# A change to a kernel

A Trainium2 kernel in Tile for eight cores. Each change is traced through the code before it is run; then its result is given, and at the end why.

## The inputs

From the reference program:

~~~python
kernel_name = 'mk_macaron_d1_jaxref_r8_c641a3'
~~~

The reference program's inputs, by name, type and shape, before any split over the cores:

~~~text
L0_attn_x: bfloat16 [4, 1024, 128]
L0_attn_gamma: bfloat16 [128]
L0_attn_w_q: bfloat16 [128, 1024]
L0_attn_w_kv: bfloat16 [128, 2048]
L0_attn_null_kv: bfloat16 [16, 4, 64]
L0_attn_q_scale: bfloat16 [64]
L0_attn_k_scale: bfloat16 [64]
L0_attn_w_out: bfloat16 [1024, 128]
L0_ffn_Wc: bfloat16 [128, 32, 4]
L0_ffn_bc: bfloat16 [32, 4]
L0_ffn_W1: bfloat16 [32, 4, 128, 32]
L0_ffn_b1: bfloat16 [32, 4, 32]
L0_ffn_W2: bfloat16 [32, 4, 128, 32]
L0_ffn_b2: bfloat16 [32, 4, 128]
~~~

## The kernel

This version passes the check below. Parts that the changes do not touch are left out, as marked.

~~~python
import contextlib
import math
import ml_dtypes
import numpy as np
import concourse.bass as bass
from concourse import mybir
from concourse.libnrt import PhysicalAddress, get_dma_mask_from_physical, logical_to_physical_core_id
from concourse.kernels.custom_comms.operand import DstId, remote_transfer
from concourse.kernels.custom_comms.subchip_allgather import NODE, plan
from concourse.masks import make_identity
A = mybir.AluOpType
F = mybir.ActivationFunctionType
AX = mybir.AxisListType
BF = mybir.dt.bfloat16
FP = mybir.dt.float32
NPBF = ml_dtypes.bfloat16
HEADS, DH, N, D = 16, 64, 1024, 128
SLOTS, PAIRS = 8, 4
KR = DH + 6
# ... lines 20 to 28 left out
def _slopes():
    start = 2.0 ** (-(2.0 ** (-(math.log2(HEADS) - 3.0))))
    return np.array([start * start**i for i in range(HEADS)], dtype=np.float32).astype(np.float64)
def _split3(v):
    hi = v.astype(NPBF)
    r = v - hi.astype(np.float64)
    mid = r.astype(NPBF)
    lo = (r - mid.astype(np.float64)).astype(NPBF)
    return np.stack([hi, mid, lo], axis=-1)
# ... lines 38 to 43 stand in the diff
    tab = np.zeros((2, 128, C_END), NPBF)
    p = np.arange(128)
    for h in range(2):
        aug = np.ones((128, PAIRS, 8, 2, 2, 6), NPBF)
        for s in range(SLOTS):
            for u in range(8):
                pos = _split3(sl[2 * s + h] * (128.0 * u + p))
                aug[:, s // 2, u, 0, s % 2, 3:6] = pos
                aug[:, s // 2, u, 1, s % 2, 0:3] = -pos
        tab[h, :, :AUG] = aug.reshape(128, AUG)
        tab[h, :, C_MASK:C_M16] = np.where(p[:, None] > p[None, :], NEG, 0.0).astype(NPBF)
        row = np.arange(128)
        tab[h, :, C_M16:C_SEL] = ((row[:, None] // 2) % 16 == np.arange(16)[None]).astype(NPBF)
        for k in range(2):
            for s in range(SLOTS):
                r = k * 8 + s
                tab[h, r, C_SEL:C_NUL] = ((row // 32 == s // 2) & (row // 16 % 2 == s % 2) & (row % 2 == k)).astype(NPBF)
                tab[h, r, C_NUL : C_NUL + 3] = 1.0
                tab[h, r, C_LM + s % 2] = 1.0
# ... lines 63 to 83 stand in the diff
        for arm in tc.SwitchCoreId([mybir.EngineType.Pool], n=NODE):
            me = plan(2, arm.node_id_4 & 1)[arm.pa.phys]
            tr = []
            for par, w in enumerate(me.writes):
                pa = PhysicalAddress.from_phys(w.dst)
                src, dst = sends(me.rank, par)
                tr.append(
                    remote_transfer(
                        dst_ids=[DstId(rid=pa.rid, pnc=pa.pnc)],
# ... lines 93 to 95 left out
                        dst=dst,
# ... lines 97 to 100 left out
def _send_to_first(tc, nc, x, obuf):
    with tc.collective(replica_groups=GROUPS, shared_outs=[obuf[:]], sems=1, stream="o") as cc:
        (sem,) = cc.sems
        for arm in tc.SwitchCoreId([mybir.EngineType.Pool], n=NODE):
# ... lines 105 to 110 left out
            cc.remote_dma_fused(
                [
                    remote_transfer(
# ... lines 114 to 117 left out
                        dst=obuf[rank].rearrange("(t p) d -> p t d", p=128),
# ... lines 119 to 124 left out
def kernel(tc, ins, outs):
# ... lines 126 to 138 left out
    ):
# ... lines 140 to 154 left out
        ident = cst.tile([128, 128], BF, name="ident")
# ... lines 156 to 162 left out
        tie = cst.tile([128, 512], BF, name="tie")
# ... lines 164 to 176 left out
        KA = cst.tile([128, 2, N], BF, name="KA")
        QA = cst.tile([128, 2, N], BF, name="QA")
# ... lines 179 to 181 left out
        with tc.psum_pool(name="psw", bufs=1) as psw:
            pw = psw.tile([128, 4, 128], BF, name="pw")
            for e in range(4):
                nc.tensor.transpose(pw[:, e, :], w2l[:, e * 128 : (e + 1) * 128], ident[:])
            nc.scalar.copy(w2t[:], pw[:].rearrange("p e d -> p (e d)"))
        with tc.collective(replica_groups=GROUPS, shared_outs=[w1[:], w2[:]], sems=2, stream="w") as cc:
            s1, s2 = cc.sems
            n1 = cc.remote_dma_broadcast_einops(w1[:], w1l[:], remote_sem=s1, repeat="R p f -> S p R f")
            n2 = cc.remote_dma_broadcast_einops(w2[:], w2t[:], remote_sem=s2, repeat="R p f -> S p R f")
# ... lines 191 to 194 left out
        def head_cols(ap2):
            return ap2.rearrange("c (s t d) -> c s t d", t=2, d=DH)[:, :, bass.ds(half, 1), :].rearrange("c s o d -> c s (o d)")
        wkq = cst.tile([128, 2, 512], BF, name="wkq")
        wv = cst.tile([128, 512], BF, name="wv")
        for t, src in (
            (wkq[:, 0], ins["L0_attn_w_kv"][:, 0:1024]),
            (wkq[:, 1], ins["L0_attn_w_q"][:, :]),
            (wv[:], ins["L0_attn_w_kv"][:, 1024:2048]),
        ):
            nc.sync.dma_start(out=t.rearrange("c (s d) -> c s d", d=DH), in_=head_cols(src))
        gam = cst.tile([128, 1], BF, name="gam")
# ... lines 206 to 214 stand in the diff
        for l in range(2):
            for i, nm in enumerate(("q", "k")):
                nc.sync.dma_start(
                    out=qs[64 * l : 64 * l + 64, i : i + 1], in_=ins[f"L0_attn_{nm}_scale"].rearrange("(d o) -> d o", o=1)
                )
        nkv = cst.tile([16, 2, DH], BF, name="nkv")
        nv = ins["L0_attn_null_kv"].rearrange("(s t) (k c) d -> k t s (c d)", t=2, c=2)
        for k in range(2):
            nc.sync.dma_start(
                out=nkv[8 * k : 8 * k + 8].rearrange("s c d -> s (c d)"),
                in_=nv[k, bass.ds(half, 1)].rearrange("o s f -> (o s) f"),
            )
        wo = cst.tile([128, PAIRS, 128], BF, name="wo")
        wov = ins["L0_attn_w_out"].rearrange("(p l t d) m -> l t d p m", l=2, t=2, d=DH)
        for l in range(2):
            nc.sync.dma_start(
                out=wo[64 * l : 64 * l + 64],
                in_=wov[l, bass.ds(half, 1)].rearrange("o d p m -> (o d) p m"),
            )
        for t in (KA, QA):
            nc.sync.dma_start(out=t[64:128].rearrange("p s n -> p (s n)"), in_=zer_dr[:])
        def consts():
            nc.gpsimd.tensor_copy(gamf[:], gam[:])
            nc.gpsimd.memset(NK[:], 0.0)
            nc.gpsimd.memset(pn[:], 0.0)
            nc.gpsimd.memset(ones[:], 1.0)
# ... lines 241 to 247 stand in the diff
            nc.gpsimd.tensor_tensor(c8d[:], qsf[:, 0:1], qsf[:, 1:2], op=A.mult)
            nc.gpsimd.tensor_scalar(c8d[:], c8d[:], 8.0, None, op0=A.mult)
            nc.gpsimd.tensor_copy(c8[0:64], c8d[0:64])
            nsq = cst.tile([16, DH], FP, name="nsq")
            nc.gpsimd.tensor_tensor(nsq[:], nkv[:, 0], nkv[:, 0], op=A.mult)
            nss = cst.tile([16, 1], FP, name="nss")
            w = DH // 2
            while w:
                o = nsq[:, 0:w] if w > 1 else nss[:]
                nc.gpsimd.tensor_tensor(o, nsq[:, 0:w], nsq[:, w : 2 * w], op=A.add)
                w //= 2
            nc.gpsimd.tensor_scalar_max(nss[:], nss[:], 1e-24)
            nmh = cst.tile([16, 1], FP, name="nmh")
            nc.gpsimd.memset(nmh[:], -0.5)
            nc.gpsimd.tensor_tensor(nss[:], nss[:], nmh[:], op=A.pow)
            ntok = cst.tile([16, KR], BF, name="ntok")
            nc.gpsimd.tensor_scalar(ntok[:, 0:DH], nkv[:, 0], nss[:, 0:1], None, op0=A.mult)
            nc.gpsimd.tensor_copy(ntok[:, DH:KR], tab[0:16, C_NUL:C_LM])
            nlm = cst.tile([16, 2], FP, name="nlm")
            nc.gpsimd.tensor_scalar(nlm[:], tab[0:16, C_LM:C_S2], nss[:, 0:1], None, op0=A.mult)
            ntd = cst.tile([16, 2, DH], BF, name="ntd")
            for l in range(2):
                nc.gpsimd.tensor_scalar(ntd[:, l], nkv[:, 0], nlm[:, l : l + 1], None, op0=A.mult)
            nvb = cst.tile([16, DH + 1], BF, name="nvb")
            nc.gpsimd.memset(nvb[:], 1.0)
            nc.gpsimd.tensor_copy(nvb[:, 0:DH], nkv[:, 1])
            bk = bankP([128, 16], BF)
            nc.tensor.transpose(bk[0:KR, :], ntok[:], ident[0:16, 0:16])
            nc.vector.tensor_copy(NK[0:KR, :], bk[0:KR, :])
            bk = bankP([128, 16], BF)
            nc.tensor.transpose(bk[:], ntd[:].rearrange("r l d -> r (l d)"), ident[0:16, 0:16])
            nc.vector.tensor_copy(NKD[:], bk[:])
            bk = bankP([128, DH + 1])
            nc.tensor.matmul(bk[:], lhsT=tab[0:16, C_SEL:C_NUL], rhs=nvb[:], start=True, stop=True)
            vb = cst.tile([128, DH + 1], BF, name="vb")
            nc.vector.tensor_copy(vb[:], bk[:])
            nc.gpsimd.tensor_tensor(
                VN[:].rearrange("r l t d -> r (l t) d"),
                vb[:].unsqueeze(1).broadcast_to((128, 16, DH + 1)),
                tab[:, C_M16:C_SEL].unsqueeze(2).broadcast_to((128, 16, DH + 1)),
                op=A.mult,
            )
# ... lines 290 to 295 stand in the diff
        pn = cst.tile([128, PAIRS, 128], BF, name="pn")
        PNT = cst.tile([128, PAIRS, 128], BF, name="PNT")
        c8 = cst.tile([128, 1], FP, name="c8")
        ones = cst.tile([128, 1], BF, name="ones")
        gamf = cst.tile([128, 1], FP, name="gamf")
        def ffn_banks(ps):
            return [
                lambda shape, dt=FP, tag=tag, n=n: ps.tile(shape, dt, tag=tag, name="b" + tag, bufs=n)
                for tag, n in (("A", 4), ("O", 2), ("P", 2))
            ]
        bankA = bankO = bankP = None
        def layernorm(x, name, twice):
            st = wrk.tile([128, 4, nc.vector.BN_STATS_DIM], FP, name=name + "st")
            mv = wrk.tile([128, 4, 2], FP, name=name + "mv")
# ... lines 310 to 312 left out
            r = wrk.tile([128, 4], FP, name=name + "r")
            if twice:
                nc.scalar.activation(r[:], mv[:, :, 1], F.Ln, scale=1.0 + EPS, bias=epst[:, 1:2])
            else:
                nc.scalar.activation(r[:], mv[:, :, 1], F.Ln, bias=epst[:, 0:1])
            nc.scalar.activation(r[:], r[:], F.Exp, scale=-0.5)
            xh = wrk.tile([128, 4, 128], BF, name=name + "xh")
            for t in range(4):
                nc.vector.tensor_scalar(
                    xh[:, t, :], x[:, t, :], mv[:, t, 0:1], r[:, t : t + 1], op0=A.subtract, op1=A.mult
                )
            return xh
        def transpose4(src, bank):
            for t in range(4):
                nc.tensor.transpose(bank[:, t, :], src[:, t, :], ident[:])
        def ffn(x, out, name):
# ... lines 329 to 338 left out
            for h in range(2):
                c = slice(256 * h, 256 * h + 256)
                nc.tensor.matmul(
# ... lines 342 to 346 left out
                    skip_group_check=True,
# ... lines 348 to 366 left out
            for t in range(4):
                for g in range(4):
                    nc.tensor.matmul(
# ... lines 370 to 374 left out
                        tile_position=(32 * g, 0),
                    )
            for g in range(4):
                eng = nc.vector.tensor_copy if g % 2 == 0 else nc.scalar.copy
                eng(pt2[:, :, 4 * g : 4 * g + 4].rearrange("d e t -> d t e"), gk[g][:])
            rps = wrk.tile([128, 16, 128], BF, name=name + "rps")
            for q in range(4):
                bk = bankA([128, 8, 4, 16])
                nc.tensor.matmul(
# ... lines 384 to 388 left out
                    skip_group_check=True,
                )
                for e in range(8):
                    ee = 8 * q + e
                    nc.tensor.matmul(
# ... lines 394 to 398 left out
                        skip_group_check=True,
# ... lines 400 to 407 left out
            for q in range(4):
# ... lines 409 to 418 left out
                eng = nc.vector.tensor_copy if q % 2 == 0 else nc.scalar.copy
# ... lines 420 to 424 left out
            for h in range(4):
# ... lines 426 to 428 left out
                eng = nc.vector.tensor_copy if h % 2 == 0 else nc.scalar.copy
# ... lines 430 to 435 left out
            for t in range(4):
                for g in range(4):
                    nc.tensor.matmul(
# ... lines 439 to 443 left out
                        tile_position=(0, 32 * g),
                        skip_group_check=True,
                    )
            for t in range(4):
                nc.vector.scalar_tensor_tensor(out[:, t], res[:, t], 0.5, x[:, t], op0=A.mult, op1=A.add)
        x1 = wrk.tile([128, 4, 128], FP, name="x1")
        with tc.psum_pool(name="psf1", bufs=1) as ps:
            bankA, bankO, bankP = ffn_banks(ps)
# ... lines 452 to 454 left out
            xn = layernorm(x1, "at", True)
# ... lines 456 to 458 left out
            nc.vector.tensor_scalar(xTo[:], pt[:].rearrange("p t c -> p (t c)"), gamf[:, 0:1], None, op0=A.mult)
            XT = wrk.tile([128, 2, 512], BF, name="XT")
            _pair_exchange(tc, nc, "x1", XT[:], lambda me, dst: (xTo[:], XT[:, me, :]))
            XTf = XT[:].rearrange("p h c -> p (h c)")
        OT = wrk.tile([128, PAIRS, N], BF, name="OT")
        rl = wrk.tile([128, PAIRS, 2, 2, 4], FP, name="rl")
        part = wrk.tile([128, 2, 4, 128], BF, name="part")
        def out_proj(qb, bk):
            for t in range(4):
                for p in range(PAIRS):
                    c = qb * 512 + t * 128
                    nc.tensor.matmul(
                        bk[:, t, :], lhsT=OT[:, p, c : c + 128], rhs=wo[:, p, :], start=(p == 0), stop=(p == PAIRS - 1)
# ... lines 472 to 484 stand in the diff
                for t in range(8):
                    On = rot.tile([128, 2, DH], BF, name="gOn")
                    c = slice(t * 128, t * 128 + 128)
                    w = c.stop
                    for l in range(2):
                        s = bass.ds(2 * p + l, 1)
                        S = ps.tile([128, 1024], FP, name="gS")
                        Sn = ps.tile([128, 2], FP, name="gSn")
                        for k in range(0, w, 512):
                            e = min(k + 512, w)
                            nc.tensor.matmul(
                                S[:, k:e], lhsT=QA[:, l, c], rhs=KA[:, l, k:e], start=True, stop=e < w, skip_group_check=True
                            )
                        nc.tensor.matmul(
                            S[:, c], lhsT=tab[:, C_MASK:C_M16], rhs=ident[:], start=False, stop=True, skip_group_check=True
                        )
                        nc.tensor.matmul(Sn[:], lhsT=QA[:, l, c], rhs=NK[:].rearrange("r (k s) -> r k s", s=8)[:, :, s].rearrange("r k o -> r (k o)"), start=True, stop=True)
                        m = rot.tile([128, 2], FP, name="gm")
                        nc.vector.tensor_reduce(m[:, 0:1], S[:, 0:w], axis=AX.X, op=A.max)
                        nc.vector.tensor_reduce(m[:, 1:2], Sn[:], axis=AX.X, op=A.max)
                        nm = rot.tile([128, 1], FP, name="gnm")
                        nc.vector.tensor_reduce(nm[:], m[:], axis=AX.X, op=A.max)
                        nc.vector.tensor_scalar(nm[:], nm[:], -1.0, None, op0=A.mult)
                        P = rot.tile([128, 9, 128], BF, name="gP")
                        nc.vector.memset(P[:, t + 1, :], 0.0)
                        nc.scalar.activation(
                            P[:, 0 : t + 1, :].rearrange("q k j -> q (k j)"), S[:, 0:w], F.Exp, bias=nm[:, 0:1]
                        )
                        j = bass.ds(32 * p + 16 * l + 2 * t, 2)
                        nc.scalar.activation(P[:, t + 1, j], Sn[:], F.Exp, bias=nm[:, 0:1])
                        O = ps.tile([128, DH + 1], FP, name="gO")
                        for k in range(t + 2):
                            bt = ps.tile([128, 128], BF, name="gbt")
                            nc.tensor.transpose(bt[:], P[:, k, :], ident[:])
                            PT = rot.tile([128, 128], BF, name="gPT")
                            nc.vector.tensor_copy(PT[:], bt[:])
                            nc.tensor.matmul(
                                O[:],
                                lhsT=PT[:],
                                rhs=vaug[:, k, s, :].rearrange("k o d -> k (o d)") if k <= t else VN[:, l, t, :],
                                start=(k == 0),
                                stop=(k == t + 1),
                            )
                        r = rot.tile([128, 1], FP, name="gr")
                        nc.vector.reciprocal(r[:], O[:, DH : DH + 1])
                        nc.vector.tensor_scalar(On[:, l, :], O[:, 0:DH], r[:, 0:1], None, op0=A.mult)
                    bt = ps.tile([128, 128], BF, name="gbt")
# ... lines 532 to 538 stand in the diff
            def bankO(shape, dt=FP):
# ... lines 540 to 550 stand in the diff
                    bk[:],
                    lhsT=wkq[:, kq, p * 128 : (p + 1) * 128],
                    rhs=XTf[:, c * 512 : (c + 1) * 512],
# ... lines 554 to 578 stand in the diff
                for kq in range(2):
                    sq = dm.pop((p, "sq", c, kq))
                    for u in range(4):
                        nc.tensor.matmul(
                            bk[:, kq, u, :],
                            lhsT=sq[:, u * 128 : (u + 1) * 128],
                            rhs=tab[:, C_S2:C_END],
# ... lines 586 to 624 stand in the diff
                    bk = bankP([128, 8, DH])
                for i in range(2):
                    u = 2 * uu + i
                    nc.tensor.matmul(
                        bk[:, 4 * i : 4 * i + 4, :].rearrange("p a d -> p (a d)"),
                        lhsT=XTf[:, u * 128 : (u + 1) * 128],
                        rhs=wkq[:, :, cols],
                        start=True,
                        stop=True,
                    )
                sq = rot.tile([128, 8, DH], FP, name="sq", bufs=3)
                nc.scalar.activation(sq[:], bk[:], F.Square)
                unit[uu] = (bk, sq)
            def unit_norm(uu):
                bk, sq = unit[uu]
                ss = rot.tile([128, 8], FP, name="ss", bufs=4)
                nc.vector.tensor_reduce(ss[:], sq[:], axis=AX.X, op=A.add)
                nc.vector.tensor_scalar_max(ss[:], ss[:], 1e-24)
                nc.scalar.activation(ss[:], ss[:], F.Ln)
                nc.scalar.activation(ss[:], ss[:], F.Exp, scale=-0.5)
                unit[uu] = (bk, ss)
            def unit_scale(uu):
                bk, rr = unit.pop(uu)
                nc.vector.tensor_tensor(
                    KQB[:, 8 * uu : 8 * uu + 8, 0:DH], bk[:], rr[:].unsqueeze(2).broadcast_to((128, 8, DH)), op=A.mult
                )
            def unit_b(uu, bk=None):
                if bk is None:
                    bk = bankP([128, 2, 2, 2, 128], BF)
                for kq in range(2):
                    for l in range(2):
                        for i in range(2):
                            nc.tensor.transpose(bk[0:KR, kq, l, i, :], KQB[:, 8 * uu + 4 * i + 2 * kq + l, :], ident[:])
                c = slice(uu * 256, uu * 256 + 256)
                nc.vector.tensor_copy(KA[0:KR, :, c], bk[0:KR, 0].rearrange("r l i c -> r l (i c)"))
                nc.vector.tensor_scalar(
                    QA[0:KR, :, c], bk[0:KR, 1].rearrange("r l i c -> r l (i c)"), c8[0:KR, 0:1], None, op0=A.mult
                )
            def null_a(p, qb, bk=None):
                if bk is None:
                    bk = bankP([128, 2, 4, 2])
                dst = pn[:, p, 32 * p : 32 * p + 32].rearrange("q (l t k) -> q l t k", l=2, k=2)[:, :, 4 * qb : 4 * qb + 4, :]
                for t in range(4):
                    c = qb * 512 + t * 128
                    if p == 0:
                        for l in range(2):
                            nc.tensor.matmul(
                                bk[:, l, t, :], lhsT=QA[:, l, c : c + 128], rhs=NK[:, l::8], start=True, stop=True
                            )
# ... lines 674 to 680 stand in the diff
                        )
                if p == 0:
                    nc.scalar.activation(dst, bk[:], F.Exp)
# ... lines 684 to 690 stand in the diff
                if bt is None:
# ... lines 692 to 766 stand in the diff
                        nc.tensor.matmul(
                            O[l][:].rearrange("q t d -> q (t d)"),
                            lhsT=PNT[:, p, :],
                            rhs=VN[:, l, 4 * qb : 4 * qb + 4, :].rearrange("r t d -> r (t d)"),
                            start=True,
                            stop=False,
                            skip_group_check=True,
# ... lines 774 to 788 stand in the diff
                for l in range(2):
                    nc.vector.reciprocal(rl[:, p, qb, l], O[l][:, :, DH])
                    nc.vector.tensor_tensor(
                        On[:, :, l, :],
                        O[l][:, :, 0:DH],
                        rl[:, p, qb, l].unsqueeze(2).broadcast_to((128, 4, DH)),
                        op=A.mult,
                    )
                return On
            def to_ot(p, qb, On):
                bk = bankP([128, 4, 128], BF)
                for t in range(4):
                    nc.tensor.transpose(bk[:, t, :], On[:, t].rearrange("p l d -> p (l d)"), ident[:])
                nc.vector.tensor_copy(OT[:, p, qb * 512 : qb * 512 + 512], bk[:].rearrange("p t c -> p (t c)"))
            extra = {}
            def at(i, f, *a):
# ... lines 805 to 861 stand in the diff
                n = len(steps)
                for i in range(-2, n + 3):
                    if 2 <= i + 2 < n and i >= 0:
                        emit_s(i + 2)
                    for f, a in extra.get(i, []):
                        f(*a)
                    if pend:
# ... lines 869 to 876 stand in the diff
            ok = wrk.tile([128, 64], BF, name="ok")
            ok1 = wrk.tile([128, 64], FP, name="ok1")
            rlf = rl[:].rearrange("p a b c d -> p (a b c d)")
            nc.vector.tensor_scalar(ok1[:], rlf, 1e-32, None, op0=A.is_ge)
            nc.vector.scalar_tensor_tensor(ok[:], rlf, 1e30, ok1[:], op0=A.is_le, op1=A.mult)
            okb = bankO([1, 64])
            nc.tensor.matmul(okb[:], lhsT=ones[:], rhs=ok[:], start=True, stop=True)
            okf = wrk.tile([1, 1], FP, name="okf")
            nc.vector.tensor_reduce(okf[:], okb[:], axis=AX.X, op=A.add)
# ... lines 886 to 888 left out
        with tc.If(good < 128 * 64):
            with tc.psum_pool(name="psg", bufs=1) as ps:
                guarded(ps)
        rec = wrk.tile([128, 2, 4, 128], BF, name="rec")
        _pair_exchange(
# ... lines 894 to 897 left out
            lambda me, dst: (part[:, dst].rearrange("p t d -> p (t d)"), rec[:, me].rearrange("p t d -> p (t d)")),
        )
        x2 = wrk.tile([128, 4, 128], FP, name="x2")
        nc.vector.tensor_tensor(x2[:], rec[:, 0], rec[:, 1], op=A.add)
        nc.vector.tensor_tensor(x2[:], x2[:], x1[:], op=A.add)
        x3 = wrk.tile([128, 4, 128], BF, name="x3")
        with tc.psum_pool(name="psf2", bufs=1) as ps:
            bankA, bankO, bankP = ffn_banks(ps)
            ffn(x2, x3, "f2")
        obuf = nc.dram_tensor("obuf", [8, 512, 128], BF)
        _send_to_first(tc, nc, x3[:], obuf)
        with tc.If(pid == 0):
            for c in range(4):
                eng = nc.sync if c % 2 == 0 else nc.scalar
# ... lines 912 to 915 left out
~~~

## The check

Each version is built for the chip and then run in the instruction-level simulator with its race detector on. The run must end, and the outputs must be finite and agree with the reference within bounds. A version can fail by a data race, a semaphore race, a deadlock, NaN or inf, wrong values, a read of memory that it has not written, or a refusal by the build. The simulator fills memory that was never written with NaN and refuses most reads of bytes that still belong to an earlier tile. Tile gives a tile its slot at its first write; tiles of one tag take their slots in the order in which the code first writes them, while other ready work may be reordered; a deadlock over slots is found when the kernel is built. The race detector takes semaphore waits and drains, with what follows from them, as order. Queue order serves between TensorE's matmuls and transposes, except in the row-tile case below; on another engine it does not order a compute instruction's write after an earlier compute instruction's read, whatever the distance. It also counts as data races, when nothing orders them, two engines on one PSUM bank and 32-partition quadrant, reads included; two matmuls from different row tiles of one tiling mode into one bank and quadrant; and two Pool instructions in which different Q7 cores both read or both write the same 16 partitions, the cores being counted from each operand's start partition. A wait on an engine's compute instruction covers its earlier compute instructions. Most reads of SBUF or PSUM bytes last written under another tensor's name are refused, padding included.

## Change 1, to the kernel above

~~~diff
--- before.py
+++ after.py
@@ -38,6 +38,7 @@
 AUG = PAIRS * 8 * 2 * 2 * 6
 AUG1 = AUG // PAIRS
 C_MASK, C_M16, C_SEL, C_NUL, C_LM, C_S2, C_END = (AUG + n for n in (0, 128, 144, 272, 278, 280, 282))
+SHIFT = 50.0
 ORDER = (1, 2, 3, 0)
 def _tables():
     sl = _slopes()
@@ -63,21 +64,26 @@
                 tab[h, r, C_NUL + 3 : C_LM] = _split3(np.array(sl[2 * s + h] * (k - 2.0)))
     tab[:, :64, C_S2] = 1.0
     tab[:, 64:, C_S2 + 1] = 1.0
-    bias = np.zeros((2, 128, 2, PAIRS, 2, 16), np.float32)
+    bias = np.zeros((2, 128, PAIRS * 32 + 72), np.float32)
     for h in range(2):
+        key = bias[h, :, PAIRS * 32 : PAIRS * 32 + 64].reshape(128, 8, 8)
         for s in range(SLOTS):
+            slope = sl[2 * s + h] if s >= 2 else 0.0
             for qb in range(2):
-                mid = 512 * qb + 256
-                nul = bias[h, :, 0, s // 2, qb].reshape(128, 2, 4, 2)
-                key = bias[h, :, 1, s // 2, qb].reshape(128, 8, 2)
-                nul[:, s % 2] = sl[2 * s + h] * (np.arange(2) - 2 - mid)
-                key[:, :, s % 2] = sl[2 * s + h] * (128 * np.arange(8) + p[:, None] - mid)
+                mid = 512 * qb + 256 if s == 2 else 512
+                nul = bias[h, :, 32 * (s // 2) + 16 * qb :][:, :16].reshape(128, 2, 4, 2)
+                nul[:, s % 2] = slope * (np.arange(2) - 2 - mid)
+                u = np.arange(4 * qb, 4 * qb + 4)
+                key[:, u, s] = np.exp(slope * (128 * u + p[:, None] - mid))
+            if s == 2:
+                bias[h, :, PAIRS * 32 + 64 : PAIRS * 32 + 68] = np.exp(slope * (128 * np.arange(4) + p[:, None] - 768) + SHIFT)
+                bias[h, :, PAIRS * 32 + 68 :] = np.exp(-512 * slope + SHIFT)
     tie = np.zeros((128, 512), NPBF)
     tie[0] = 1.0
     tie[1:4] = np.tile(_split3(np.linspace(0.0, 1e-6, 32, dtype=np.float32).astype(np.float64)).T, (1, 16))
     oh = np.zeros((128, 32, 64), NPBF)
     oh[np.arange(32), np.arange(32)] = 1.0
-    return tab, tie, oh.reshape(128, 2048), np.zeros((64, 2 * N), NPBF), bias.reshape(2, 128, 256)
+    return tab, tie, oh.reshape(128, 2048), np.zeros((64, 2 * N), NPBF), bias
 def _pair_exchange(tc, nc, name, out, sends):
     with tc.collective(replica_groups=GROUPS, shared_outs=[out], sems=1, stream=name) as cc:
         (sem,) = cc.sems
@@ -206,9 +212,9 @@
         nc.sync.dma_start(out=gam[:], in_=ins["L0_attn_gamma"].rearrange("(d o) -> d o", o=1))
         tab = cst.tile([128, C_END], BF, name="tab")
         nc.sync.dma_start(out=tab[:], in_=tab_dr[bass.ds(half, 1)].rearrange("o p c -> (o p) c"))
-        bias = cst.tile([128, 2, PAIRS, 2, 16], FP, name="bias")
+        bias = cst.tile([128, PAIRS * 32 + 72], FP, name="bias")
         nc.sync.dma_start(
-            out=bias[:].rearrange("p a b c d -> p (a b c d)"),
+            out=bias[:],
             in_=bias_dr[bass.ds(half, 1)].rearrange("o p c -> (o p) c"),
         )
         qs = cst.tile([128, 2], BF, name="qs")
@@ -241,7 +247,9 @@
             nc.gpsimd.tensor_copy(
                 KQB[:, :, DH:KR], tab[:, 0:AUG1].rearrange("p (a b) -> p a b", b=6)
             )
-            nc.gpsimd.memset(vaug[:, :, :, DH : DH + 1], 1.0)
+            nc.gpsimd.tensor_copy(vaug[:, :, :, DH], eb)
+            nc.gpsimd.tensor_copy(vlow[:, :, DH], bias[:, PAIRS * 32 + 64 : PAIRS * 32 + 68])
+            nc.gpsimd.memset(shift[:], -SHIFT)
             nc.gpsimd.memset(c8[:], 1.0)
             qsf = cst.tile([128, 2], FP, name="qsf")
             nc.gpsimd.tensor_copy(qsf[:], qs[:])
@@ -290,6 +298,10 @@
         KQB = cst.tile([128, 32, KR], BF, name="KQB")
         vaug = cst.tile([128, 8, SLOTS, DH + 1], BF, name="vaug")
         NK = cst.tile([128, 16], BF, name="NK")
+        vlow = cst.tile([128, 4, DH + 1], BF, name="vlow")
+        low = bias[:, PAIRS * 32 + 68 :]
+        shift = cst.tile([128, 1], FP, name="shift")
+        eb = bias[:, PAIRS * 32 : PAIRS * 32 + 64].rearrange("p (u s) -> p u s", s=8)
         NKD = cst.tile([128, 16], BF, name="NKD")
         c8d = cst.tile([128, 1], FP, name="c8d")
         VN = cst.tile([128, 2, 8, DH + 1], BF, name="VN")
@@ -472,13 +484,18 @@
                     )
             nc.vector.tensor_copy(part[:, qb], bk[:])
         def guarded(ps):
+            for u in range(8):
+                bk = ps.tile([128, 512], FP, tag="gu", name="guv")
+                nc.tensor.matmul(bk[:], lhsT=XTf[:, u * 128 : (u + 1) * 128], rhs=wv[:], start=True, stop=True)
+                nc.scalar.copy(vaug[:, u, :, 0:DH], bk[:].rearrange("p (s d) -> p s d", d=DH))
+            nc.gpsimd.memset(vaug[:, :, :, DH : DH + 1], 1.0)
             with tc.For_i(0, PAIRS, 1) as p:
                 nc.vector.tensor_copy(
                     KQB[:, :, DH:KR].unsqueeze(1),
                     tab[:, 0:AUG].rearrange("p (q a b) -> p q a b", b=6, q=PAIRS)[:, bass.ds(p, 1)],
                 )
                 for uu in range(4):
-                    unit_a(uu, ps.tile([128, 8, DH], FP, name="gua"), bass.ds(128 * p, 128))
+                    unit_a(uu, ps.tile([128, 8, DH], FP, tag="gu", name="gua"), bass.ds(128 * p, 128))
                     unit_norm(uu)
                     unit_scale(uu)
                     unit_b(uu, ps.tile([128, 2, 2, 2, 128], BF, name="gub"))
@@ -532,7 +549,7 @@
                     nc.tensor.transpose(bt[:], On[:].rearrange("q l d -> q (l d)"), ident[:])
                     nc.vector.tensor_copy(OT[:, bass.ds(p, 1), c].rearrange("r o c -> r (o c)"), bt[:])
             for qb in range(2):
-                out_proj(qb, ps.tile([128, 4, 128], FP, name="gpo"))
+                out_proj(qb, ps.tile([128, 4, 128], FP, tag="gu", name="gpo"))
         with tc.psum_pool(name="psa", bufs=1) as ps:
             def bankS():
                 return ps.tile([128, 512], FP, tag="S", name="bS", bufs=3)
@@ -540,11 +557,24 @@
                 return ps.tile(shape, dt, tag="O", name="bO", bufs=2)
             def bankP(shape, dt=FP):
                 return ps.tile(shape, dt, tag="P", name="bP", bufs=3)
-            def prep_v(u, bk, eng):
+            def v_mm(u, bk):
                 nc.tensor.matmul(bk[:], lhsT=XTf[:, u * 128 : (u + 1) * 128], rhs=wv[:], start=True, stop=True)
-                eng(vaug[:, u, :, 0:DH], bk[:].rearrange("p (s d) -> p s d", d=DH))
+            def v_out(u, bk):
+                nc.vector.tensor_tensor(
+                    vaug[:, u, :, 0:DH],
+                    bk[:].rearrange("p (s d) -> p s d", d=DH),
+                    eb[:, u].unsqueeze(2).broadcast_to((128, SLOTS, DH)),
+                    op=A.mult,
+                )
+            def prep_v(u):
+                bk = bankP([128, 512])
+                v_mm(u, bk)
+                v_out(u, bk)
+            def v_low():
+                for u in range(4):
+                    nc.gpsimd.tensor_scalar(vlow[:, u, 0:DH], vaug[:, u, 2, 0:DH], low[:, u : u + 1], None, op0=A.mult)
             dm = {}
-            def d_proj(p, c, kq, evac=nc.vector.tensor_copy, square=None, bk=None):
+            def d_proj(p, c, kq, square=None, bk=None, on_act=False):
                 if bk is None:
                     bk = bankP([128, 512])
                 nc.tensor.matmul(
@@ -554,25 +584,20 @@
                     start=True,
                     stop=True,
                 )
-                if kq == 0:
-                    if c == 0:
-                        dm[p, "k"] = rot.tile([128, N], BF, name="KT")
-                        dm[p, "q"] = rot.tile([128, N], BF, name="QT")
-                    raw = dm[p, "k"][:, c * 512 : (c + 1) * 512]
-                else:
-                    raw = rot.tile([128, 512], BF, name="qraw")[:]
-                    dm[p, "raw", c] = raw
+                if kq == 0 and c == 0:
+                    dm[p, 0] = rot.tile([128, N], BF, name="KT")
+                    dm[p, 1] = rot.tile([128, N], BF, name="QT")
+                raw = rot.tile([128, 512], BF, name="raw", bufs=5)
+                dm[p, "raw", c, kq] = raw
                 sq = rot.tile([128, 512], BF, name="dsq", bufs=4)
                 dm[p, "sq", c, kq] = sq
                 if square == "psum":
                     nc.scalar.activation(sq[:], bk[:], F.Square)
-                    evac(raw, bk[:])
-                    return
-                evac(raw, bk[:])
+                nc.vector.tensor_copy(raw[:], bk[:])
                 if square == "act":
-                    nc.scalar.activation(sq[:], raw, F.Square)
-                else:
-                    nc.gpsimd.tensor_tensor(sq[:], raw, raw, op=A.mult)
+                    nc.scalar.activation(sq[:], raw[:], F.Square)
+                elif square is None:
+                    nc.gpsimd.tensor_tensor(sq[:], raw[:], raw[:], op=A.mult)
             def d_ss(p, c, bk=None):
                 if bk is None:
                     bk = bankP([128, 2, 4, 2])
@@ -586,39 +611,34 @@
                             start=True,
                             stop=True,
                         )
-                rr = rot.tile([128, 2, 4, 2], FP, name="drr", bufs=5)
-                nc.vector.tensor_scalar_max(rr[:], bk[:], 1e-24)
-                nc.scalar.activation(rr[:], rr[:], F.Ln)
-                nc.scalar.activation(rr[:], rr[:], F.Exp, scale=-0.5)
-                hl = rot.tile([128, 2, 4, 2], BF, name="dhl", bufs=3)
-                nc.vector.tensor_copy(hl[:, 0], rr[:, 1])
-                nc.vector.tensor_tensor(hl[:, 1], rr[:, 1], hl[:, 0], op=A.subtract)
+                ss = rot.tile([128, 2, 4, 2], FP, name="dss", bufs=3)
+                nc.vector.tensor_scalar_max(ss[:], bk[:], 1e-24)
+                nc.scalar.activation(ss[:], ss[:], F.Ln)
+                rr = rot.tile([128, 2, 4, 2], BF, name="drr", bufs=3)
+                nc.scalar.activation(rr[:], ss[:], F.Exp, scale=-0.5)
                 dm[p, "rr", c] = rr
-                dm[p, "hl", c] = hl
-            def d_q(p, c, bk=None):
+            def d_scale(p, c, kq, bk=None):
                 if bk is None:
                     bk = bankP([128, 4, 128])
-                hl = dm.pop((p, "hl", c))
+                rr = dm[p, "rr", c]
                 for u in range(4):
-                    for h in range(2):
-                        for l in range(2):
-                            nc.tensor.matmul(
-                                bk[64 * l : 64 * l + 64, u, :],
-                                lhsT=hl[:, h, u, l : l + 1].broadcast_to((128, DH)),
-                                rhs=ident[:],
-                                start=(h == 0),
-                                stop=(h == 1),
-                                tile_position=(0, 64 * l),
-                                skip_group_check=True,
-                            )
-                nc.vector.scalar_tensor_tensor(
-                    dm[p, "q"][:, c * 512 : (c + 1) * 512],
-                    dm.pop((p, "raw", c)),
-                    c8d[:, 0:1],
-                    bk[:].rearrange("p u c -> p (u c)"),
-                    op0=A.mult,
-                    op1=A.mult,
-                )
+                    for l in range(2):
+                        nc.tensor.matmul(
+                            bk[64 * l : 64 * l + 64, u, :],
+                            lhsT=rr[:, kq, u, l : l + 1].broadcast_to((128, DH)),
+                            rhs=ident[:],
+                            start=True,
+                            stop=True,
+                            tile_position=(0, 64 * l),
+                            skip_group_check=True,
+                        )
+                dst = dm[p, kq][:, c * 512 : (c + 1) * 512]
+                raw = dm.pop((p, "raw", c, kq))
+                spread = bk[:].rearrange("p u c -> p (u c)")
+                if kq == 0:
+                    nc.vector.tensor_tensor(dst, raw[:], spread, op=A.mult)
+                else:
+                    nc.vector.scalar_tensor_tensor(dst, raw[:], c8d[:, 0:1], spread, op0=A.mult, op1=A.mult)
             unit = {}
             def unit_a(uu, bk=None, cols=slice(0, 128)):
                 if bk is None:
@@ -674,7 +694,7 @@
                     else:
                         nc.tensor.matmul(
                             bk[:, :, t, :].rearrange("q l k -> q k l"),
-                            lhsT=dm[p, "q"][:, c : c + 128],
+                            lhsT=dm[p, 1][:, c : c + 128],
                             rhs=NKD[:].rearrange("r (k s) -> r k s", s=8)[:, :, 2 * p : 2 * p + 2],
                             start=True,
                             stop=True,
@@ -684,7 +704,7 @@
                 else:
                     nb = rot.tile([128, 2, 4, 2], FP, name="nb", bufs=2)
                     nc.vector.tensor_tensor(
-                        nb[:], bk[:], bias[:, 0, p, qb].rearrange("q (l t k) -> q l t k", l=2, k=2), op=A.add
+                        nb[:], bk[:], bias[:, 32 * p + 16 * qb : 32 * p + 16 * qb + 16].rearrange("q (l t k) -> q l t k", l=2, k=2), op=A.add
                     )
                     nc.scalar.activation(dst, nb[:], F.Exp)
             def null_b(p, qb, bt=None):
@@ -692,75 +712,81 @@
                     bt = bankP([128, 128], BF)
                 nc.tensor.transpose(bt[:], pn[:, p, :], ident[:])
                 nc.vector.tensor_copy(PNT[:, p, :], bt[:])
-            steps = [(p, qb, u) for p in ORDER for qb in range(2) for u in range(4 * qb + 3, -1, -1)]
+            steps = []
+            for p in ORDER:
+                for qb in range(2):
+                    steps.append((p, qb, ((4 * qb + 1, 0), (4 * qb + 3, 384))))
+                    steps += [(p, qb, ((u, 0),)) for u in (4 * qb + 2, *range(4 * qb, -1, -1))]
             live = {}
             def emit_s(i):
-                p, qb, u = steps[i]
+                p, qb, tiles = steps[i]
                 q0 = qb * 512
-                c0 = max(0, 128 * u - q0)
-                w = 512 - c0
-                diag = 128 * u >= q0
+                banks = [bankS() for _ in range(2)]
+                w = 0
+                diag = [at0 for u, at0 in tiles if u >= 4 * qb]
+                for u, at0 in tiles:
+                    c0 = max(0, 128 * u - q0)
+                    w = at0 + 512 - c0
+                    for l in range(2):
+                        if p > 0:
+                            h = slice(64 * l, 64 * l + 64)
+                            nc.tensor.matmul(
+                                banks[l][:, at0:w],
+                                lhsT=dm[p, 0][h, u * 128 : (u + 1) * 128],
+                                rhs=dm[p, 1][h, q0 + c0 : q0 + 512],
+                                start=True,
+                                stop=True,
+                                tile_position=(64 * l, 0),
+                                skip_group_check=True,
+                            )
+                        else:
+                            nc.tensor.matmul(
+                                banks[l][:, at0:w],
+                                lhsT=KA[:, l, u * 128 : (u + 1) * 128],
+                                rhs=QA[:, l, q0 + c0 : q0 + 512],
+                                start=True,
+                                stop=at0 not in diag,
+                                skip_group_check=True,
+                            )
+                if p == 0:
+                    for l in range(2):
+                        for at0 in diag:
+                            nc.tensor.matmul(
+                                banks[l][:, at0 : at0 + 128],
+                                lhsT=ident[:],
+                                rhs=tab[:, C_MASK:C_M16],
+                                start=False,
+                                stop=True,
+                                skip_group_check=True,
+                            )
                 Ps = []
-                banks = [bankS() for _ in range(2)]
-                if p > 0:
-                    for l in range(2):
-                        h = slice(64 * l, 64 * l + 64)
-                        nc.tensor.matmul(
-                            banks[l][:, 0:w],
-                            lhsT=dm[p, "k"][h, u * 128 : (u + 1) * 128],
-                            rhs=dm[p, "q"][h, q0 + c0 : q0 + 512],
-                            start=True,
-                            stop=True,
-                            tile_position=(64 * l, 0),
-                        )
                 for l in range(2):
-                    S = banks[l]
-                    m = diag and p == 0
-                    if p == 0:
-                        nc.tensor.matmul(
-                            S[:, 0:w],
-                            lhsT=KA[:, l, u * 128 : (u + 1) * 128],
-                            rhs=QA[:, l, q0 + c0 : q0 + 512],
-                            start=True,
-                            stop=not m,
-                            skip_group_check=True,
-                        )
-                    if m:
-                        nc.tensor.matmul(
-                            S[:, 0:128],
-                            lhsT=ident[:],
-                            rhs=tab[:, C_MASK:C_M16],
-                            start=False,
-                            stop=True,
-                            skip_group_check=True,
-                        )
                     P = rot.tile([128, 512], BF, name="P", bufs=8)
-                    if p == 0:
-                        nc.scalar.activation(P[:, 0:w], S[:, 0:w], F.Exp)
+                    if early(p, qb, tiles[0][0], l):
+                        nc.scalar.activation(P[:, 0:w], banks[l][:, 0:w], F.Exp, bias=shift[:, 0:1])
                     else:
-                        nc.scalar.activation(
-                            P[:, 0:w],
-                            S[:, 0:w],
-                            F.Exp,
-                            bias=bias[:, 1, p, qb, 2 * u + l : 2 * u + l + 1],
-                            scale=dm[p, "rr", u // 4][:, 0, u % 4, l : l + 1],
-                        )
+                        nc.scalar.activation(P[:, 0:w], banks[l][:, 0:w], F.Exp)
                     if diag and p > 0:
+                        v = P[:].rearrange("p (b c) -> p b c", c=128)[:, 0:1] if len(diag) == 1 else P[:].rearrange(
+                            "p (b c) -> p b c", c=128
+                        )[:, ::3]
                         nc.gpsimd.affine_select(
-                            P[:, 0:128],
-                            P[:, 0:128],
-                            pattern=[[1, 128]],
+                            v,
+                            v,
+                            pattern=[[0, len(diag)], [1, 128]],
                             compare_op=A.is_ge,
                             fill=0.0,
                             base=0,
                             channel_multiplier=-1,
                         )
                     Ps.append(P)
-                live[i] = (Ps, c0)
+                live[i] = Ps
+            def early(p, qb, u, l):
+                return p == 1 and l == 0 and qb == 1 and u < 4
             def emit_pv(i):
-                p, qb, u = steps[i]
-                Ps, c0 = live.pop(i)
-                if u == 4 * qb + 3:
+                p, qb, tiles = steps[i]
+                Ps = live.pop(i)
+                if i == 0 or steps[i - 1][0:2] != (p, qb):
                     O = [bankO([128, 4, DH + 1]) for _ in range(2)]
                     live["O"] = O
                     for l in range(2):
@@ -774,15 +800,18 @@
                         )
                 O = live["O"]
                 for l in range(2):
-                    for t in range(c0 // 128, 4):
-                        nc.tensor.matmul(
-                            O[l][:, t, :],
-                            lhsT=Ps[l][:, t * 128 - c0 : t * 128 - c0 + 128],
-                            rhs=vaug[:, u, 2 * p + l, :],
-                            start=False,
-                            stop=(u == 0),
-                            skip_group_check=True,
-                        )
+                    for u, at0 in tiles:
+                        c0 = max(0, 128 * u - qb * 512)
+                        for t in range(c0 // 128, 4):
+                            c = at0 + t * 128 - c0
+                            nc.tensor.matmul(
+                                O[l][:, t, :],
+                                lhsT=Ps[l][:, c : c + 128],
+                                rhs=vlow[:, u, :] if early(p, qb, u, l) else vaug[:, u, 2 * p + l, :],
+                                start=False,
+                                stop=(u == 0),
+                                skip_group_check=True,
+                            )
             def normalise(p, qb):
                 O = live["O"]
                 On = rot.tile([128, 4, 2, DH], BF, name="On")
@@ -805,57 +834,54 @@
                 extra.setdefault(i, []).append((f, a))
             def start():
                 p = ORDER[0]
-                vk = []
-                def v_mm(u):
-                    bk = bankO([128, 512])
-                    nc.tensor.matmul(bk[:], lhsT=XTf[:, u * 128 : (u + 1) * 128], rhs=wv[:], start=True, stop=True)
-                    vk.append(bk)
-                def v_out(u):
-                    nc.scalar.copy(vaug[:, u, :, 0:DH], vk[u][:].rearrange("p (s d) -> p s d", d=DH))
+                def bank4():
+                    return bankS()[:].rearrange("p (u c) -> p u c", u=4)
                 E = mybir.EngineType
                 with tc.manual_schedule(engines={E.PE, E.Activation, E.DVE}):
+                    d_proj(p, 0, 1, square="psum")
                     d_proj(p, 0, 0, square="act")
-                    d_proj(p, 0, 1, square="psum")
-                    v_mm(0)
-                    v_mm(1)
+                    vk = [bankO([128, 512]) for _ in range(2)]
+                    v_mm(1, vk[0])
+                    v_mm(3, vk[1])
                     d_ss(p, 0)
-                    v_out(0)
-                    d_q(p, 0, bankS()[:].rearrange("p (u c) -> p u c", u=4))
-                    v_out(1)
-                    v_mm(2)
-                    v_mm(3)
+                    v_out(1, vk[0])
+                    d_scale(p, 0, 1, bank4())
+                    d_scale(p, 0, 0, bank4())
+                    v_out(3, vk[1])
                     emit_s(0)
                     null_a(p, 0)
-                    v_out(2)
                     null_b(p, 0)
                     emit_s(1)
-                    v_out(3)
             def d_prep(p, c, i):
                 at(i, d_proj, p, c, 0)
                 at(i, d_proj, p, c, 1)
                 at(i + 2, d_ss, p, c)
-                at(i + 3, d_q, p, c)
+                at(i + 3, d_scale, p, c, 0)
+                at(i + 3, d_scale, p, c, 1)
+            at(-2, prep_v, 2)
+            at(-1, prep_v, 0)
+            d_prep(ORDER[0], 1, -2)
             for u in range(4, 8):
-                at(u - 4, lambda u: prep_v(u, bankP([128, 512]), nc.scalar.copy), u)
-            d_prep(ORDER[0], 1, -2)
+                at(u - 3, prep_v, u)
+            at(1, v_low)
             at(1, null_a, ORDER[0], 1)
             at(2, null_b, ORDER[0], 1)
             for k in range(1, PAIRS):
                 p = ORDER[k]
-                b = 12 * (k - 1)
+                b = 10 * (k - 1)
                 if p > 0:
-                    d_prep(p, 0, b + 3)
-                    d_prep(p, 1, b + 6)
-                at(b + 10, null_a, p, 0)
-                at(b + 11, null_b, p, 0)
-                at(b + 14, null_a, p, 1)
-                at(b + 15, null_b, p, 1)
+                    d_prep(p, 0, b + 2)
+                    d_prep(p, 1, b + 5)
+                at(b + 8, null_a, p, 0)
+                at(b + 9, null_b, p, 0)
+                at(b + 11, null_a, p, 1)
+                at(b + 12, null_b, p, 1)
             for uu in range(4):
-                k = 9 + 6 * uu
+                k = 8 + 5 * uu
                 at(k, unit_a, uu)
                 at(k + 2, unit_norm, uu)
                 at(k + 3, unit_scale, uu)
-                at(k + 5, unit_b, uu)
+                at(k + 4, unit_b, uu)
             if True:
                 start()
                 pend = []
@@ -869,8 +895,8 @@
                         to_ot(*pend.pop(0))
                     if 2 <= i <= n + 1:
                         emit_pv(i - 2)
-                        p, qb, u = steps[i - 2]
-                        if u == 0:
+                        p, qb, tiles = steps[i - 2]
+                        if tiles[0][0] == 0:
                             pend.append((p, qb, normalise(p, qb)))
             for qb in range(2):
                 out_proj(qb, bankP([128, 4, 128]))
~~~

### Trace

1. The hunks, in order.
   - `SHIFT` is added.
   - The host table `bias` becomes `[2,128,200]`: null biases in 0:128, key factors in 128:192, `vlow` ones in 192:196, `low` in 196:200. The `bias` tile and its DMA follow that shape.
   - `consts` writes `vaug[..., DH]` from `eb`, then `vlow[:, :, DH]` and `shift`.
   - `guarded` rebuilds `vaug`, and several of its tiles share tag `gu`.
   - `prep_v` splits into `v_mm`/`v_out`; `v_low` is new.
   - `d_proj` writes `raw` (bufs 5). `d_ss` leaves `rr` in bf16. `d_scale` replaces `d_q` and writes both KT (`dm[p,0]`) and QT (`dm[p,1]`).
   - `null_a` uses the new `bias` indices.
   - `steps` packs tiles 4qb+1 and 4qb+3 into one bank. `emit_s`, `early` and `emit_pv` follow.
   - `start` and the `at` schedule are renumbered.

2. Host table. `bias[h, :, 32*(s//2)+16*qb:][:, :16]` splits a unit-stride axis, so the reshape stays a view and the assignment reaches `bias`. `key[:, u, s]` has shape (128,4), as does `128 * u + p[:, None]`. For slot 2 on the first half, slope is 0.707^5 = 0.177, and `mid` is 256 for qb=0 and 768 for qb=1. `vlow` is exp(slope(128u+p-256)) times exp(-512 slope+50), which equals the printed column exp(slope(128u+p-768)+50). The activation bias of -50 cancels the shift. The smallest value is about exp(-86), near the bottom of normal fp32 but still inside. The numbers agree.

3. New operands. `v_out` reads one PSUM tensor and one SBUF tensor on VectorE. So does `d_scale`, with `raw` in SBUF and `spread` in PSUM. The Trainium skill allows a VectorE instruction at most one tensor input from PSUM, and both keep to it. `v_low` and the new copies in `consts` run on Pool with SBUF operands only. `[:, ::3]` on four blocks selects blocks 0 and 3, which are columns 0 and 384. These are legal.

4. Slots in `start`. Tag S: `d_scale` kq=1 takes slot 0 and kq=0 takes slot 1; `emit_s(0)` takes 2 and 0; `emit_s(1)` takes 1 and 2. Each reuse waits on a `d_scale` VectorE read or on the Exp of step 0, both earlier in the code. Tag P: two projections, `d_ss`, `null_a`, `null_b` take 0, 1, 2, 0, 1. Tag O: two value banks, freed by `v_out` before `emit_pv(0)`. PSUM totals 3+2+3 = 8 banks. No cycle appears.

5. Step list. For each p, qb=0 gives (1,3), 2, 0, which is three steps; the old list gave four. qb=1 gives (5,7), 6, 4, 3, 2, 1, 0, which is seven. So p takes ten steps, matching `b = 10 * (k - 1)`. In the packed bank, tile 1 has c0=128 and fills 0:384; tile 3 has c0=384 and fills 384:512. `emit_pv` reads `c = at0 + t*128 - c0`, so tile 3 at t=3 reads column 384. Correct.

6. Does every `emit_s` come after the `d_scale` calls that fill its KT and QT? For k ≥ 1 with p > 0, `d_prep(p, 0, b+2)` scales at b+5, and `emit_s(b+10)` is called at i=b+8. `d_prep(p, 1, b+5)` scales at b+8, and the first qb=1 step, b+13, is called at i=b+11. Both are safe. For p=0 the last `unit_b` is at 8+15+4 = 27, and `emit_s(30)` is called at i=28. Safe.

7. The first pair, p = `ORDER[0]` = 1, by hand. `start` runs `d_scale(p, 0, 1)` and `d_scale(p, 0, 0)`, which write columns 0:512 of QT and KT, then emits steps 0 and 1. `d_prep(ORDER[0], 1, -2)` places `d_proj` at -2, `d_ss` at 0 and both `d_scale` calls at `i + 3` = 1. The loop body runs `emit_s(i + 2)` first and `for f, a in extra.get(i, [])` after it. At i=0 it emits step 2, (1, 0, u=0), within 0:512. At i=1 it emits step 3, which is (1, 1, ((5,0),(7,384))), before the extras of i=1.

8. What step 3 reads: `lhsT=dm[p, 0][h, 640:768]` and `rhs=dm[p, 1][h, 640:1024]`, then KT 896:1024 and QT 896:1024. The only writers of columns 512:1024 of these tiles are the two `d_scale(1, 1, ...)` calls, which come after it in the code. `d_proj` no longer writes KT; it writes `raw`. Tile takes dependencies from trace order, so the later VectorE writes become writes after this read and cannot be moved ahead of it. In the old schedule qb=1 began at step 4, emitted at i=2, one trip after `d_q` at 1. The three-step qb=0 removed that trip.

9. Could those bytes hold something valid? `dm[p, 0]` and `dm[p, 1]` are the first KT and QT tiles from `rot`, and only 0:512 has been written by then. No printed line touches columns 512:1024 before. The matmul reads never-written memory, which the simulator fills with NaN. This happens on every schedule.

10. The packed bank for p=0. Tile 4qb+1 writes 0:384 with `start=True`, tile 4qb+3 writes 384:512 with `start=True`, and only then come the masks with `start=False`. The Trainium skill's PSUM page says such a first matmul clears the written bits of the whole 2 KiB bank on its quadrants. Columns 0:128 therefore have clear bits, and the mask overwrites the scores instead of adding: allowed keys get score 0. The mask at 384:512 adds correctly. This is a second certain fault, but it gives finite wrong scores and arrives at steps 30 and 33.

11. For p>0 the same pair of `start=True` matmuls does no harm, since nothing is added there and data is not cleared. Within one step each of the two banks receives only one row tile, `64 * l`, so no two row tiles of that step meet in it.

12. Could `guarded` hide both faults? A NaN in `rl` fails `is_ge`, so `good < 128 * 64` would take the fallback, which recomputes `OT` and `part`. That helps only if the run survives the earlier read, and the check counts the read itself as a failure.

13. Remaining places. `raw` holds at most four live tiles of five. `rr` is now read only in `d_scale`. `v_low` at 1 follows `prep_v` 2 and 0 at -2 and -1 and precedes the first `vlow` use at step 6. `prep_v(7)` at 4 precedes `emit_pv(3)` at 5. Nothing further turns up.

14. Weighing. The read in step 8 is certain and comes first, ahead of the mask overwrite in step 10. NaN values would be its consequence; its cause is a read of columns that are never written before it. The forecast is a read of unwritten memory in `emit_s(3)`.

Verdict before the run: it reads memory that it has not written, or goes out of bounds (chance of passing: 4 in 100).

### Result

The version read memory that it had not written, or went out of bounds.

~~~text
concourse.bass_interp.WorkerFailure: Worker process crashed during simulation: 1 (exit code 1), 2 (exit code 1), 3 (exit code 1), 4 (exit code 1), 5 (exit code 1), 6 (exit code 1), 7 (exit code 1), 8 (exit code 1)
Worker 1 raised RuntimeError: Attempt to read data for sbuf tensor KT_650 (id: 76) accessed memory that's uninitialized
(The other workers' errors are in this exception's `raised`, and on stderr.)
~~~

## Trying a fix

Steps 7 and 8 found it: the message's `KT_650` is the first pair's KT, whose columns 512:1024 `emit_s(3)` reads before `d_scale(1, 1, 0)` writes them. The preparation must start one trip sooner. Step 10's mask overwrite is mended too.

~~~diff
--- before.py
+++ after.py
@@ -745,5 +745,5 @@
                                 lhsT=KA[:, l, u * 128 : (u + 1) * 128],
                                 rhs=QA[:, l, q0 + c0 : q0 + 512],
-                                start=True,
+                                start=at0 == 0,
                                 stop=at0 not in diag,
                                 skip_group_check=True,
@@ -861,5 +861,5 @@
             at(-2, prep_v, 2)
             at(-1, prep_v, 0)
-            d_prep(ORDER[0], 1, -2)
+            d_prep(ORDER[0], 1, -3)
             for u in range(4, 8):
                 at(u - 3, prep_v, u)
@@ -887,5 +887,5 @@
                 pend = []
                 n = len(steps)
-                for i in range(-2, n + 3):
+                for i in range(-3, n + 3):
                     if 2 <= i + 2 < n and i >= 0:
                         emit_s(i + 2)
~~~

Both `d_scale` calls now run in trip 0, before `emit_s(3)` in trip 1. For p=0 the tile at column 384 finds clear bits and overwrites, while columns 0:384 keep theirs, so both masks add. Four `raw` and four `dsq` tiles still fit. The P banks only change order. The remaining risks are the accuracy of bf16 `rr` and a reordering of the packed matmuls, both judged modest. Chance of passing: 77 in 100.

The patched version passed the check.

The run passed, so no read of unwritten KT or QT columns remains in the simulator; the patched version was not run on a chip. The patch cures the fault and gives up no part of the change; it adds one trip. "The preparation must start one trip sooner" is too strong: `d_proj` could stay at -2 if `d_ss` ran at -1 and both `d_scale` calls at 0. No run tested the `start=at0 == 0` hunk alone.

## Why change 1 failed

The deciding rule is the check's: a matmul's read of unwritten bytes is an error. Tile takes the order of accesses from the code, so it cannot move the later write ahead of the read. Before the change the four-step qb=0 gave one more trip, and KT was filled directly by `evac(raw, bk[:])` in `d_proj`, at -2. A chip would be harmed too: by the code, the matmul multiplies whatever those bytes held.

The trace in hindsight. The forecast before the first run was right. Steps 5, 7 and 8 decided it, by counting three steps for qb=0 and placing `emit_s` ahead of the extras. The result settles step 9's question whether the bytes "hold something valid".

Step 10's mask overwrite was not reached by the failing run. By the code, `start=at0 == 0` removes it from the patched version, though no run showed that fault.

To carry over. When a change alters the step list of a software pipeline or moves a write to another stage, recompute, for the start of the pipeline as well as its steady part, the trip that emits each read and the trip that calls its writer, including which of the two the loop body runs first. When two matmuls come to share a bank that a later one accumulates into, check which `start=True` clears it.
